# A change to a kernel

A Trainium2 kernel in raw Bass. Each change is traced through the code before it is run; then its result is given, and at the end why.

## The inputs

The reference program's inputs, by name, type and shape:

~~~text
r_dense_features: float32 [512, 128]
ids: int32 [512, 26]
tbl_0: float32 [1000, 128]
tbl_1: float32 [12500, 128]
tbl_2: float32 [1000, 128]
tbl_3: float32 [12500, 128]
tbl_4: float32 [1000, 128]
tbl_5: float32 [1250, 128]
tbl_6: float32 [12500, 128]
tbl_7: float32 [12500, 128]
tbl_8: float32 [125000, 128]
tbl_9: float32 [12500, 128]
tbl_10: float32 [12500, 128]
tbl_11: float32 [12500, 128]
tbl_12: float32 [1250, 128]
tbl_13: float32 [1000, 128]
tbl_14: float32 [1250, 128]
tbl_15: float32 [12500, 128]
tbl_16: float32 [1000, 128]
tbl_17: float32 [1000, 128]
tbl_18: float32 [12500, 128]
tbl_19: float32 [1250, 128]
tbl_20: float32 [1000, 128]
tbl_21: float32 [1000, 128]
tbl_22: float32 [1000, 128]
tbl_23: float32 [1000, 128]
tbl_24: float32 [1000, 128]
tbl_25: float32 [1000, 128]
W_top1: float32 [607, 512]
b_top1: float32 [512]
W_top2: float32 [512, 256]
b_top2: float32 [256]
W_top3: float32 [256, 1]
~~~

## The kernel

This version passes the check below. Lines that stand in the diff are not repeated here, as marked.

~~~python
from contextlib import ExitStack
import concourse.bass as bass
from concourse import mybir
B = 512
D = 128
VOCAB = [1000, 12500, 1000, 12500, 1000, 1250, 12500, 12500, 125000, 12500, 12500, 12500, 1250, 1000,
         1250, 12500, 1000, 1000, 12500, 1250, 1000, 1000, 1000, 1000, 1000, 1000]
NT = len(VOCAB)
F = NT + 1
P = 128
T = B // P
QS = 32
SLOTS = P // 4
# ... lines 14 to 43 stand in the diff
    ITEMS += [("hot", _i)] + AFTER_HOT[_i]
ITEMS += [("group", _t, _g) for _t in range(1, T) for _g in range(NG)]
BANKS, _turned = [], 0
# ... lines 47 to 61 stand in the diff
    return ITEMS.index(("hot", i)) + 1
def zs_done(t, c):
    if t < T - 1:
        return len(WHOLE) * (t + 1)
    return len(WHOLE) * t + PIECES_READ[c]
def pair_rows():
    rows = []
    for f in range(F):
        for k in range(1, SHIFTS + 1):
# ... lines 71 to 77 stand in the diff
    with ExitStack() as ctx:
        def sb(name, shape, dt=fp32):
            return ctx.enter_context(nc.sbuf_tensor(name, shape, dt))
        def pb(name, shape):
            return ctx.enter_context(nc.psum_tensor(name, shape, fp32))
        def sem(name):
# ... lines 84 to 100 stand in the diff
        idle = sb("idle", [P, 512], bf16)
        zs = sb("zs", [P, ZROWS * QS])
        flat = sb("flat", [P, PAIRS])
        pairs = sb("pairs", [KP, PC, P])
# ... lines 105 to 134 stand in the diff
        s_lo = sem("s_lo")
        s_onehot = sem("s_onehot")
        s_tr = sem("s_tr")
        s_act = sem("s_act")
        s_dve = sem("s_dve")
        s_gram = sem("s_gram")
        s_zs = sem("s_zs")
        s_flat = sem("s_flat")
        s_pt = sem("s_pt")
        s_pairs = sem("s_pairs")
        s_pairs_dve = sem("s_pairs_dve")
        s_l1 = sem("s_l1")
# ... lines 147 to 195 stand in the diff
            kind, *which = ITEMS[n]
# ... lines 197 to 236 stand in the diff
                    copy_here(item)
# ... lines 238 to 245 stand in the diff
                    z = bass.AP(z.tensor, z.offset + shift + c * PF * (QS + 1), [z.ap[0], [QS + 1, (end - c) * PF], [shift, SHIFTS]])
                    act.wait_ge(s_zs, zs_done(t, end - 1))
                    if t:
                        act.wait_ge(s_pt, t)
# ... lines 250 to 262 stand in the diff
                else:
# ... lines 264 to 303 stand in the diff
                if i:
# ... lines 305 to 322 stand in the diff
                    without_first(i, 1)
                    compare(i, range(HR))
                for h, half in enumerate(HALVES):
                    dve.wait_ge(s_mid, 2 * i + h + 1)
# ... lines 327 to 372 stand in the diff
            def bank_free(n):
                if BANKS[n] in BANKS[:n]:
                    last = max(m for m in range(n) if BANKS[m] == BANKS[n])
# ... lines 376 to 388 stand in the diff
                        if k % (HR // 2) == 0:
# ... lines 390 to 396 stand in the diff
                pe.wait_ge(s_dense, 16)
                for t in range(T):
                    last = nc.tensor.transpose(p_tr[0][:, t * P : (t + 1) * P], dense_rows[:, t, :], eye)
                last.then_inc(s_tr, 1)
# ... lines 401 to 420 stand in the diff
            pe.wait_ge(s_small, 16)
            for i in range(HOT):
                pick_hot(i)
                for kind, *which in AFTER_HOT[i]:
                    if kind == "dense":
# ... lines 426 to 515 stand in the diff
    from concourse.bass_utils import run_bass_kernel_spmd as run
    nc = bacc.Bacc("TRN2", target_bir_lowering=False, num_devices=1)
    arrays = {}
    def given(name, a):
        a = np.ascontiguousarray(a)
        arrays[name] = a
        return nc.dram_tensor(name, a.shape, mybir.dt.from_np(a.dtype), kind="ExternalInput").ap()
    w1 = np.asarray(inputs["W_top1"])
# ... lines 524 to 531 stand in the diff
        given("hot_ids", np.asarray(inputs["ids"])[:, HOT_TABLES].T),
# ... lines 533 to 540 stand in the diff
~~~

## The check

Each version is built for the chip and then run in the instruction-level simulator with its race detector on. The run must end, and the outputs must be finite and agree with the reference within bounds. A version can fail by a data race, a semaphore race, a deadlock, NaN or inf, wrong values, a read of memory that it has not written, or a refusal by the build. The simulator fills memory that was never written with NaN and refuses most reads of bytes that still belong to an earlier tile. The race detector takes semaphore waits and drains, with what follows from them, as order. Queue order serves between TensorE's matmuls and transposes, except in the row-tile case below; on another engine it does not order a compute instruction's write after an earlier compute instruction's read, whatever the distance. It also counts as data races, when nothing orders them, two engines on one PSUM bank and 32-partition quadrant, reads included; two matmuls from different row tiles of one tiling mode into one bank and quadrant; and two Pool instructions in which different Q7 cores both read or both write the same 16 partitions, the cores being counted from each operand's start partition. A wait on an engine's compute instruction covers its earlier compute instructions. Most reads of SBUF or PSUM bytes last written under another tensor's name are refused, padding included.

## Change 1, to the kernel above

~~~diff
--- before.py
+++ after.py
@@ -14,30 +14,33 @@
 H1, H2 = 512, 256
 N1, N2 = H1 // P, H2 // P
 WARM = 12
-HOT_FROM = [0, 0, 0, 0, 0, 0, 0, 3]
-HOT = len(HOT_FROM)
+HOT = 9
 HOT_ROWS = min(VOCAB)
 HR = 8
 HP = HOT_ROWS // HR
 HALVES = [slice(0, HR // 2), slice(HR // 2, HR)]
+HA = HP // 16 * 16
+RAWS = 3
+LANDED = 32
 HOT_TABLES = [i for i in range(NT) if VOCAB[i] == HOT_ROWS][:HOT]
 TABLES = HOT_TABLES + [i for i in range(NT) if i not in HOT_TABLES]
 FEATURES = [0] + [1 + i for i in TABLES]
-NG = 6
-FIRST_GATHERED = [sum(t >= start for start in HOT_FROM) for t in range(T)]
-STARTS = [[first, first + 4, first + 8, first + 12, first + 16, NT - 1, NT] for first in FIRST_GATHERED]
-GROUPS = [[range(starts[g], starts[g + 1]) for g in range(NG)] for starts in STARTS]
+GATHERED = NT - HOT
+GROUPS = [range(a, min(a + 4, NT)) for a in range(HOT, NT, 4)]
+NG = len(GROUPS)
 SHIFTS = (F - 1) // 2
 ZROWS = F + SHIFTS
 PAIRS = F * SHIFTS
 PC = 3
 KP = PAIRS // PC
 PF = F // PC
+GRAM_PARTS = 8
+PART = SLOTS // GRAM_PARTS
 WHOLE = [(0, F, 0), (F, ZROWS, 0)]
 SECOND_END = 2 * PF + SHIFTS
 PIECES = [(0, PF, 0), (PF + 1, F, PF + 1), (F, SECOND_END, 0), (SECOND_END, ZROWS, SECOND_END - F)]
 PIECES_READ = [1, 3, 4]
-TURNS = [1, 2, 3, 3, 4, 5]
+TURNS = [1, 2, 4, 5, 6, 7]
 AFTER_HOT = [[("dense",)] * (_i == 0) + [("group", 0, _g) for _g in range(NG) if TURNS[_g] == _i] for _i in range(HOT)]
 ITEMS = []
 for _i in range(HOT):
@@ -47,15 +50,12 @@
 for _item in ITEMS:
     BANKS.append(2 + _item[1] % 2 if _item[0] == "hot" else _turned % 2)
     _turned += _item[0] != "hot"
-FILL = [[(0,), (1,), (2, 3), (4,), (), (), (5,)]] + [[(), (0,), (1, 2), (3,), (), (), (4, 5)]] * (T - 3)
-FILL += [[(), (0,), (1, 2), (), (3,), (4, 5), ()], [()] * 7]
-BY_VECTOR = [(), (2, 3, 5)] + [(1, 2, 5)] * (T - 2)
-EYE, HOT_ROW, W3, B1, B2 = 0, P, P + HR, P + HR + N2, P + HR + N2 + N1
-PACKED = B2 + N2
+BY_VECTOR = [(), (1, 3), (1, 3), (1, 3)]
+FILL = [[(0, 1), (2, 3), (4,), ()], [(), (0, 1, 2), (3, 4), ()], [(), (0, 1), (2,), (3, 4)]]
+EYE, HOT_ROW, B1 = 0, P, P + HR
+PACKED = B1 + N1
 def by_vector(item):
     return item[0] == "group" and item[2] in BY_VECTOR[item[1]]
-def hot_columns(i):
-    return slice(HOT_FROM[i] * P, B)
 def copies(n, vector):
     return sum(by_vector(x) == vector for x in ITEMS[: n + 1])
 def hot_done(i):
@@ -71,7 +71,7 @@
             lo, hi = sorted((FEATURES[f], FEATURES[(f + k) % F]))
             rows.append(D + lo * F - lo * (lo + 1) // 2 + hi - lo - 1)
     return rows
-def build(nc, dense, ids, hot_ids, tables, w1, w2, packed, out):
+def build(nc, dense, ids, hot_ids, tables, w1, w2, b2, w3, packed, out, ids_half):
     fp32, bf16, fp16, i32 = mybir.dt.float32, mybir.dt.bfloat16, mybir.dt.float16, mybir.dt.int32
     ALU = mybir.AluOpType
     ACT = mybir.ActivationFunctionType
@@ -84,17 +84,18 @@
             return ctx.enter_context(nc.semaphore(name))
         idx = sb("idx", [P, T, NT], i32)
         dense_rows = sb("dense_rows", [P, T, D])
-        rows = sb("rows", [P, T, NT - FIRST_GATHERED[0], D])
+        rows = sb("rows", [P, T, GATHERED, D])
         xt = sb("xt", [D, T, P, F])
+        xd = sb("xd", [D, T, P])
         small = sb("small", [P, PACKED])
         eye = small[:, EYE : EYE + P]
         hot_row = small[0:HP, HOT_ROW : HOT_ROW + HR]
-        w3s = small[:, W3 : W3 + N2]
         b1s = small[:, B1 : B1 + N1]
-        b2s = small[:, B2 : B2 + N2]
-        ids32 = [sb(f"ids32{i}", [HP, B], i32) for i in range(2)]
-        idb = [sb(f"idb{i}", [HP, B], fp16) for i in range(2)]
-        raw = [sb(f"raw{i}", [HP, HR, D]) for i in range(2)]
+        ids32 = sb("ids32", [P, B], i32)
+        ids_rows = sb("ids_rows", [HOT, B], i32)
+        ids16 = sb("ids16", [HOT, B], fp16)
+        idb = sb("idb", [P, HOT, B], fp16)
+        raw = [sb(f"raw{i}", [HP, HR, D]) for i in range(RAWS)]
         rest = sb("rest", [HP, HR, D])
         parts = [sb(f"parts{i}", [HP, 3, HR, D], bf16) for i in range(2)]
         onehot = [sb(f"onehot{i}", [HP, HR, B], bf16) for i in range(2)]
@@ -105,30 +106,39 @@
         w1s = sb("w1s", [P, 2 + PC, H1])
         w1d = sb("w1d", [P, H1])
         w2s = sb("w2s", [P, N1, H2])
+        ones = sb("ones", [1, P])
+        b2s = sb("b2s", [1, H2])
+        w3s = sb("w3s", [P, H2])
         h1 = sb("h1", [P, N1, P])
-        h2 = sb("h2", [P, N2, P])
-        y = sb("y", [1, B])
+        weighted = sb("weighted", [P, H2])
+        y = sb("y", [P, T])
         p_tr = [pb(f"p_tr{i}", [P, 512]) for i in range(2)]
         p_gram = pb("p_gram", [P, SLOTS * QS])
         p_pair = pb("p_pair", [P, 512])
         p_h1 = [pb(f"p_h1{i}", [P, 512]) for i in range(2)]
         p_h2 = pb("p_h2", [P, 512])
-        p_h2s = [p_h2[:, 0:P], p_pair[:, 3 * P : 4 * P]]
         p_items = p_tr + p_h1
         p_last_pairs = [p_pair, p_tr[0], p_tr[1]]
         s_ids = sem("s_ids")
-        s_hot_ids = [sem(f"s_hot_ids{i}") for i in range(2)]
+        s_first_ids = sem("s_first_ids")
+        s_ids_rows = sem("s_ids_rows")
+        s_ids16 = sem("s_ids16")
+        s_ids_half = sem("s_ids_half")
+        s_idb = [sem(f"s_idb{i}") for i in range(3)]
+        s_first_idb = sem("s_first_idb")
         s_dense = sem("s_dense")
         s_small = sem("s_small")
-        s_w1 = sem("s_w1")
+        s_w1d_in = sem("s_w1d_in")
+        s_w1p = sem("s_w1p")
         s_w2 = sem("s_w2")
-        s_raw = [sem(f"s_raw{i}") for i in range(2)]
+        s_w3 = sem("s_w3")
+        s_first_raw = [sem(f"s_first_raw{h}") for h in range(2)]
+        s_raw = [sem(f"s_raw{i}") for i in range(RAWS)]
         s_rows = [[sem(f"s_rows{t}_{g}") for g in range(NG)] for t in range(T)]
         s_idle = sem("s_idle")
+        s_ones = sem("s_ones")
         s_clear = sem("s_clear")
         s_w1d = sem("s_w1d")
-        s_idb0 = sem("s_idb0")
-        s_idb = sem("s_idb")
         s_hi = sem("s_hi")
         s_rest = sem("s_rest")
         s_mid = sem("s_mid")
@@ -147,49 +157,59 @@
         s_h1a = sem("s_h1a")
         s_h1b = sem("s_h1b")
         s_l2 = sem("s_l2")
-        s_h2a = sem("s_h2a")
-        s_h2b = sem("s_h2b")
-        s_l3 = sem("s_l3")
         s_y = sem("s_y")
         s_out = sem("s_out")
         block = ctx.enter_context(nc.Block())
+        def raw_landed(i):
+            return s_raw[i % RAWS], LANDED * (i // RAWS + (i % RAWS != 0))
         @block.sync
         def _(sp):
             def load_hot(i):
                 table = tables[HOT_TABLES[i]].rearrange("(p k) d -> p k d", k=HR)
-                sp.dma_start(raw[i % 2][:, :, :], table).then_inc(s_raw[i % 2], 16)
-            def load_ids(i):
-                sp.dma_start(ids32[i % 2][:, :], hot_ids[i : i + 1, :].to_broadcast([HP, B])).then_inc(s_hot_ids[i % 2], 16)
+                for part in (slice(0, HA), slice(HA, HP)):
+                    sp.dma_start(raw[i % RAWS][part, :, :], table[part, :, :]).then_inc(s_raw[i % RAWS], 16)
+            def spread_ids(a, b):
+                rows_of = bass.AP(ids_half.tensor, ids_half.offset + a * B, [[0, P], [B, b - a], [1, B]])
+                return sp.dma_start(idb[:, a:b, :], rows_of)
             sp.dma_start(idx[:, :, :], ids.rearrange("(t p) f -> p t f", p=P)).then_inc(s_ids, 16)
-            load_ids(0)
-            load_hot(0)
-            load_ids(1)
+            first = tables[HOT_TABLES[0]].rearrange("(p k) d -> p k d", k=HR)
+            for h, half in enumerate(HALVES):
+                for part in (slice(0, HA), slice(HA, HP)):
+                    sp.dma_start(raw[0][part, half, :], first[part, half, :]).then_inc(s_first_raw[h], 16)
+            sp.wait_ge(s_ids16, 1)
+            sp.dma_start(ids_half, ids16[:, :]).then_inc(s_ids_half, 16)
             load_hot(1)
+            sp.wait_ge(s_ids_half, 16)
+            spread_ids(1, 2).then_inc(s_idb[0], 16)
             sp.dma_start(dense_rows[:, :, :], dense.rearrange("(t p) d -> p t d", p=P)).then_inc(s_dense, 16)
-            for i in range(2, HOT):
-                if i == 2:
-                    sp.wait_ge(s_idb0, 1)
-                else:
-                    sp.wait_ge(s_idb, i - 2)
-                load_ids(i)
-                sp.wait_ge(s_hi, 2 * (i - 1))
-                sp.wait_ge(s_rest, 2 * (i - 1))
+            spread_ids(2, 4).then_inc(s_idb[1], 16)
+            load_hot(2)
+            spread_ids(4, HOT).then_inc(s_idb[2], 16)
+            w1_pairs = w1[2 * D :, :].rearrange("(c p) n -> p c n", p=KP)
+            w2_rows = w2.rearrange("(k p) n -> p k n", p=P)
+            for i in range(RAWS, HOT):
+                sp.wait_ge(s_hi, 2 * (i - RAWS + 1))
+                sp.wait_ge(s_rest, 2 * (i - RAWS + 1))
                 load_hot(i)
-                if i == 2:
-                    sp.dma_start(w1s[:, 0:2, :], w1[0 : 2 * D, :].rearrange("(k p) n -> p k n", p=D)).then_inc(s_w1, 16)
-                    sp.dma_start(w1s[0:KP, 2 : 2 + PC, :], w1[2 * D :, :].rearrange("(c p) n -> p c n", p=KP)).then_inc(s_w1, 16)
-                    sp.dma_start(w2s[:, :, :], w2.rearrange("(k p) n -> p k n", p=P)).then_inc(s_w2, 16)
-            sp.wait_ge(s_y, T)
-            sp.dma_start(out.rearrange("b o -> o b"), y[:, :]).then_inc(s_out, 16)
-            sp.wait_ge(s_out, 16)
+                if i == RAWS:
+                    sp.dma_start(w1s[:, 0:2, :], w1[0 : 2 * D, :].rearrange("(k p) n -> p k n", p=D)).then_inc(s_w1d_in, 16)
+                elif i <= RAWS + PC:
+                    c = i - RAWS - 1
+                    sp.dma_start(w1s[0:KP, 2 + c, :], w1_pairs[:, c, :]).then_inc(s_w1p, 16)
+                elif i == RAWS + PC + 1:
+                    sp.dma_start(w2s[:, :, :], w2_rows).then_inc(s_w2, 16)
+            for t in range(T):
+                sp.wait_ge(s_y, t + 1)
+                sp.dma_start(out[t * P : (t + 1) * P, :], y[:, t : t + 1]).then_inc(s_out, 16)
+            sp.wait_ge(s_out, 16 * T)
         @block.gpsimd
         def _(pool):
             pool.wait_ge(s_ids, 16)
             for t in range(T):
                 for g in range(NG):
-                    for j in GROUPS[t][g]:
+                    for j in GROUPS[g]:
                         pool.indirect_dma_start(
-                            rows[:, t, j - FIRST_GATHERED[0], :], None, tables[TABLES[j]],
+                            rows[:, t, j - HOT, :], None, tables[TABLES[j]],
                             bass.IndirectOffsetOnAxis(ap=idx[:, t, j : j + 1], axis=0),
                         ).then_inc(s_rows[t][g], 16)
         def copy_out(copy, n):
@@ -197,40 +217,43 @@
             bank = p_items[BANKS[n]]
             if kind == "group":
                 t, g = which
-                size, f = len(GROUPS[t][g]), 1 + GROUPS[t][g][0]
+                size, f = len(GROUPS[g]), 1 + GROUPS[g][0]
                 dst = xt[:, t, :, f : f + size].rearrange("d b f -> d f b")
                 return copy(dst, bank[:, 0 : size * P].rearrange("d (f b) -> d f b", f=size))
-            f, t0 = (1 + which[0], HOT_FROM[which[0]]) if which else (0, 0)
-            return copy(xt[:, t0:, :, f], bank[:, t0 * P :].rearrange("d (t b) -> d t b", b=P))
+            f = 1 + which[0] if which else 0
+            return copy(xt[:, :, :, f], bank[:, :].rearrange("d (t b) -> d t b", b=P))
         @block.scalar
         def _(act):
+            act.dma_start(ids_rows[:, :], hot_ids).then_inc(s_ids_rows, 16)
+            act.dma_start(ids32[:, :], hot_ids[0:1, :].to_broadcast([P, B])).then_inc(s_first_ids, 16)
             act.dma_start(small[:, :], packed).then_inc(s_small, 16)
             def copy_here(item):
                 n = ITEMS.index(item)
                 if not by_vector(item):
                     act.wait_ge(s_tr, n + 1)
+                    if item == ("dense",):
+                        nc.scalar.copy(xd[:, :, :], p_items[BANKS[n]][:, :].rearrange("d (t b) -> d t b", b=P))
                     copy_out(nc.scalar.copy, n).then_inc(s_act, 1)
-            def ids_out(i):
-                act.wait_ge(s_hot_ids[i % 2], 16 * (i // 2 + 1))
-                if i >= 2:
-                    act.wait_ge(s_onehot, HR * (i - 1))
-                nc.scalar.copy(idb[i % 2][:, hot_columns(i)], ids32[i % 2][:, hot_columns(i)]).then_inc(s_idb, 1)
             def first_part(i):
-                act.wait_ge(s_raw[i % 2], 16 * (i // 2 + 1))
+                if i:
+                    act.wait_ge(*raw_landed(i))
                 if i >= 2:
                     act.wait_ge(s_tr, hot_done(i - 2))
-                for half in HALVES:
-                    nc.scalar.copy(parts[i % 2][:, 0, half, :], raw[i % 2][:, half, :]).then_inc(s_hi, 1)
+                for h, half in enumerate(HALVES):
+                    if i == 0:
+                        act.wait_ge(s_first_raw[h], LANDED)
+                    nc.scalar.copy(parts[i % 2][:, 0, half, :], raw[i % RAWS][:, half, :]).then_inc(s_hi, 1)
             def second_part(i):
                 for h, half in enumerate(HALVES):
                     act.wait_ge(s_rest, 2 * i + h + 1)
                     nc.scalar.copy(parts[i % 2][:, 1, half, :], rest[:, half, :]).then_inc(s_mid, 1)
             first_part(0)
+            act.dma_start(w3s[:, :], w3.to_broadcast([P, H2])).then_inc(s_w3, 16)
+            act.dma_start(b2s[:, :], b2).then_inc(s_w3, 16)
             second_part(0)
             for i in range(HOT):
                 if i + 1 < HOT:
                     first_part(i + 1)
-                    ids_out(i + 1)
                     second_part(i + 1)
                 copy_here(("hot", i))
                 for item in AFTER_HOT[i]:
@@ -238,8 +261,9 @@
             act.wait_ge(s_small, 16)
             for t in range(T):
                 def fill(step):
-                    for g in FILL[t][step]:
-                        copy_here(("group", t + 1, g))
+                    if t < T - 1:
+                        for g in FILL[t][step]:
+                            copy_here(("group", t + 1, g))
                 def pick(c, end):
                     z = zs[:, :]
                     shift = 1 if t == T - 1 and c == 0 else QS
@@ -250,13 +274,13 @@
                     once = flat[:, c * KP : end * KP].rearrange("p (f k) -> p f k", k=SHIFTS)
                     nc.scalar.copy(once, z).then_inc(s_flat, 1)
                 fill(0)
-                fill(1)
                 if t < T - 1:
                     pick(0, PC)
-                    fill(2)
+                fill(1)
+                if t:
+                    act.wait_ge(s_l1, 2 * t)
+                if t < T - 1:
                     act.wait_ge(s_pt, t + 1)
-                    if t:
-                        act.wait_ge(s_l1, 2 * t)
                     for a, b in ((0, 1), (1, PC)):
                         turned = p_pair[0:KP, a * P : b * P].rearrange("p (c b) -> p c b", b=P)
                         nc.scalar.copy(pairs[:, a:b, :], turned).then_inc(s_pairs, 1)
@@ -264,40 +288,37 @@
                     def pairs_out(c):
                         act.wait_ge(s_pt, t + c + 1)
                         nc.scalar.copy(pairs[:, c, :], p_last_pairs[c][0:KP, 0:P]).then_inc(s_pairs, 1)
-                    act.wait_ge(s_l1, 2 * t)
                     pick(0, 1)
                     pairs_out(0)
                     pick(1, 2)
                     pick(2, 3)
                     pairs_out(2)
-                fill(3)
+                fill(2)
                 act.wait_ge(s_l1, 2 * t + 1)
                 if t:
-                    act.wait_ge(s_l2, 2 * t)
+                    act.wait_ge(s_l2, t)
                 for n in range(N1 // 2):
                     nc.scalar.activation(h1[:, n, :], p_h1[0][:, n * P : (n + 1) * P], ACT.Relu,
                                          bias=b1s[:, n : n + 1]).then_inc(s_h1a, 1)
-                fill(4)
-                fill(5)
-                act.wait_ge(s_l2, 2 * t + 1)
-                if t:
-                    act.wait_ge(s_l3, t)
-                nc.scalar.activation(h2[:, 0, :], p_h2s[0], ACT.Relu, bias=b2s[:, 0:1]).then_inc(s_h2a, 1)
-                fill(6)
+                fill(3)
         @block.vector
         def _(dve):
             nc.vector.memset(idle[:, :], 0.0).then_inc(s_idle, 1)
+            nc.vector.memset(ones[:, :], 1.0).then_inc(s_ones, 1)
+            dve.wait_ge(s_ids_rows, 16)
+            nc.vector.tensor_copy(ids16[:, :], ids_rows[:, :]).then_inc(s_ids16, 1)
+            dve.wait_ge(s_first_ids, 16)
+            nc.vector.tensor_copy(idb[0:HP, 0, :], ids32[0:HP, :]).then_inc(s_first_idb, 1)
             dve.wait_ge(s_small, 16)
             def compare(i, ks):
-                if i:
-                    dve.wait_ge(s_idb, i)
-                else:
-                    dve.wait_ge(s_idb0, 1)
+                if i == 0:
+                    dve.wait_ge(s_first_idb, 1)
+                else:
+                    dve.wait_ge(s_idb[(i > 1) + (i > 3)], 16)
                 if i >= 2:
                     dve.wait_ge(s_tr, hot_done(i - 2))
-                cols = hot_columns(i)
                 for k in ks:
-                    nc.vector.tensor_scalar(onehot[i % 2][:, k, cols], idb[i % 2][:, cols], hot_row[:, k : k + 1], None,
+                    nc.vector.tensor_scalar(onehot[i % 2][:, k, :], idb[0:HP, i, :], hot_row[:, k : k + 1], None,
                                             ALU.is_equal).then_inc(s_onehot, 1)
             def without_first(i, h):
                 dve.wait_ge(s_hi, 2 * i + h + 1)
@@ -305,18 +326,17 @@
                     dve.wait_ge(s_mid, 2 * i)
                     dve.wait_ge(s_lo, 2 * i)
                 half = HALVES[h]
-                nc.vector.tensor_sub(rest[:, half, :], raw[i % 2][:, half, :], parts[i % 2][:, 0, half, :]).then_inc(s_rest, 1)
-            dve.wait_ge(s_hot_ids[0], 16)
-            nc.vector.tensor_copy(idb[0][:, :], ids32[0][:, :]).then_inc(s_idb0, 1)
+                nc.vector.tensor_sub(rest[:, half, :], raw[i % RAWS][:, half, :], parts[i % 2][:, 0, half, :]).then_inc(s_rest, 1)
             for i in range(HOT):
                 if i == HOT // 2:
                     nc.vector.memset(p_gram[:, :], 0.0).then_inc(s_clear, 1)
-                    dve.wait_ge(s_w1, 32)
+                if i == HOT - 2:
+                    dve.wait_ge(s_w1d_in, 16)
                     nc.vector.tensor_add(w1d[:, :], w1s[:, 0, :], w1s[:, 1, :]).then_inc(s_w1d, 1)
                 if i == 0:
-                    compare(i, range(HR - 2))
+                    compare(i, range(HR // 2))
                     without_first(i, 0)
-                    compare(i, range(HR - 2, HR))
+                    compare(i, range(HR // 2, HR))
                     without_first(i, 1)
                 else:
                     without_first(i, 0)
@@ -327,46 +347,45 @@
                     dve.wait_ge(s_rest, 2 * i + h + 1)
                     nc.vector.tensor_sub(parts[i % 2][:, 2, half, :], rest[:, half, :], parts[i % 2][:, 1, half, :]).then_inc(s_lo, 1)
             def results_out(t):
-                row = y[:, t * P : (t + 1) * P].rearrange("o (s q) -> o q s", q=4)
-                dve.wait_ge(s_l3, t + 1)
-                nc.vector.tensor_copy(row, p_h2[0:1, N2 * P : (N2 + 1) * P].rearrange("o (q s) -> o q s", q=4)).then_inc(s_y, 1)
+                dve.wait_ge(s_l2, t + 1)
+                nc.vector.scalar_tensor_tensor(weighted[:, :], p_h2[:, 0:H2], 0.0, w3s[:, :], ALU.max, ALU.mult,
+                                               accum_out=y[:, t : t + 1]).then_inc(s_y, 1)
             for t in range(T):
                 def fill(step):
-                    for g in FILL[t][step]:
-                        item = ("group", t + 1, g)
-                        n = ITEMS.index(item)
-                        if by_vector(item):
-                            dve.wait_ge(s_tr, n + 1)
-                            copy_out(nc.vector.tensor_copy, n).then_inc(s_dve, 1)
+                    if t < T - 1:
+                        for g in FILL[t][step]:
+                            item = ("group", t + 1, g)
+                            n = ITEMS.index(item)
+                            if by_vector(item):
+                                dve.wait_ge(s_tr, n + 1)
+                                copy_out(nc.vector.tensor_copy, n).then_inc(s_dve, 1)
                 z = zs[:, :].rearrange("p (g f) -> p g f", f=QS)
                 gram = p_gram[:, :].rearrange("p (s g) -> p g s", g=QS)
+                fill(0)
+                if t == T - 1:
+                    results_out(t - 1)
                 dve.wait_ge(s_gram, t + 1)
                 if t:
                     dve.wait_ge(s_flat, t)
                 for a, b, g in WHOLE if t < T - 1 else PIECES:
                     nc.vector.transpose(z[:, a:b, :], gram[:, g : g + b - a, :]).then_inc(s_zs, 1)
-                if t == T - 1:
+                if t == 0:
+                    dve.wait_ge(s_w3, 32)
+                elif t < T - 1:
+                    results_out(t - 1)
+                else:
                     dve.wait_ge(s_pt, t + 2)
                     dve.wait_ge(s_l1, 2 * t)
                     nc.vector.tensor_copy(pairs[:, 1, :], p_last_pairs[1][0:KP, 0:P]).then_inc(s_pairs_dve, 1)
-                    results_out(t - 1)
-                for step in (0, 1, 2, 3):
-                    fill(step)
+                fill(1)
+                fill(2)
                 dve.wait_ge(s_l1, 2 * t + 2)
                 if t:
-                    dve.wait_ge(s_l2, 2 * t)
+                    dve.wait_ge(s_l2, t)
                 for n in range(N1 // 2, N1):
                     nc.vector.tensor_scalar(h1[:, n, :], p_h1[1][:, (n - 2) * P : (n - 1) * P], b1s[:, n : n + 1], 0.0,
                                             ALU.add, ALU.max).then_inc(s_h1b, 1)
-                fill(4)
-                fill(5)
-                dve.wait_ge(s_l2, 2 * t + 2)
-                if t:
-                    dve.wait_ge(s_l3, t)
-                nc.vector.tensor_scalar(h2[:, 1, :], p_h2s[1], b2s[:, 1:2], 0.0, ALU.add, ALU.max).then_inc(s_h2b, 1)
-                fill(6)
-                if t < T - 2:
-                    results_out(t)
+                fill(3)
             results_out(T - 1)
         @block.tensor
         def _(pe):
@@ -376,13 +395,12 @@
                     vector = by_vector(ITEMS[last])
                     pe.wait_ge(s_dve if vector else s_act, copies(last, vector))
             def features_copied(t):
-                n = max(ITEMS.index(("group", t, NG - 1)), *(ITEMS.index(("hot", i)) for i in range(HOT) if HOT_FROM[i] <= t))
+                n = max(ITEMS.index(("group", t, NG - 1)), ITEMS.index(("hot", HOT - 1)))
                 pe.wait_ge(s_act, copies(n, False))
                 if copies(n, True):
                     pe.wait_ge(s_dve, copies(n, True))
             def pick_hot(i):
                 n = ITEMS.index(("hot", i))
-                cols = hot_columns(i)
                 bank_free(n)
                 for j, made in enumerate((s_hi, s_mid, s_lo)):
                     for k in range(HR):
@@ -390,7 +408,7 @@
                             pe.wait_ge(made, 2 * i + 1 + k // (HR // 2))
                         if j == 0:
                             pe.wait_ge(s_onehot, HR * i + k + 1)
-                        last = nc.tensor.matmul(p_items[BANKS[n]][:, cols], parts[i % 2][:, j, k, :], onehot[i % 2][:, k, cols],
+                        last = nc.tensor.matmul(p_items[BANKS[n]][:, :], parts[i % 2][:, j, k, :], onehot[i % 2][:, k, :],
                                                 start=j == k == 0, stop=j == 2 and k == HR - 1)
                 last.then_inc(s_tr, 1)
             def turn_dense():
@@ -401,20 +419,56 @@
             def turn_group(t, g):
                 n = ITEMS.index(("group", t, g))
                 bank_free(n)
-                pe.wait_ge(s_rows[t][g], 16 * len(GROUPS[t][g]))
-                for m, j in enumerate(GROUPS[t][g]):
-                    last = nc.tensor.transpose(p_items[BANKS[n]][:, m * P : (m + 1) * P], rows[:, t, j - FIRST_GATHERED[0], :], eye)
+                pe.wait_ge(s_rows[t][g], 16 * len(GROUPS[g]))
+                for m, j in enumerate(GROUPS[g]):
+                    last = nc.tensor.transpose(p_items[BANKS[n]][:, m * P : (m + 1) * P], rows[:, t, j - HOT, :], eye)
                 last.then_inc(s_tr, 1)
-            def layer1(t, k, outputs=range(N1)):
-                for n in outputs:
-                    if k == 0:
-                        w, x = w1d[:, n * P : (n + 1) * P], xt[:, t, :, 0].rearrange("d (s q) -> d q s", q=4)
+            def gram(t, part):
+                if part == 0:
+                    features_copied(t)
+                    if t:
+                        pe.wait_ge(s_zs, zs_done(t - 1, PC - 1))
                     else:
-                        w, x = w1s[0:KP, 1 + k, n * P : (n + 1) * P], pairs[:, k - 1, :]
-                    last = nc.tensor.matmul(p_h1[n // 2][:, n % 2 * P : (n % 2 + 1) * P], w, x, start=k == 0 and n % 2 == 0, stop=k == PC,
-                                            skip_group_check=True)
-                    if k == PC and n % 2:
-                        last.then_inc(s_l1, 1)
+                        pe.wait_ge(s_clear, 1)
+                for s in range(part * PART, (part + 1) * PART):
+                    for q in range(4):
+                        x = xt[:, t, q * SLOTS + s, :]
+                        last = nc.tensor.matmul(p_gram[q * QS : q * QS + F, s * QS : s * QS + F], x, x, start=True, stop=True)
+                if part == GRAM_PARTS - 1:
+                    last.then_inc(s_gram, 1)
+            def layer1_dense(t):
+                if t:
+                    pe.wait_ge(s_h1a, 2 * t)
+                    pe.wait_ge(s_h1b, 2 * t)
+                else:
+                    pe.wait_ge(s_w1d, 1)
+                for n in range(N1):
+                    nc.tensor.matmul(p_h1[n // 2][:, n % 2 * P : (n % 2 + 1) * P], w1d[:, n * P : (n + 1) * P], xd[:, t, :],
+                                     start=n % 2 == 0, stop=False, skip_group_check=True)
+            def turn_pairs(t, c, bank):
+                pe.wait_ge(s_flat, t + (c + 1 if t == T - 1 else 1))
+                return nc.tensor.transpose(bank, flat[:, c * KP : (c + 1) * KP], eye)
+            def layer1(n, c):
+                last = nc.tensor.matmul(p_h1[n // 2][:, n % 2 * P : (n % 2 + 1) * P], w1s[0:KP, 2 + c, n * P : (n + 1) * P],
+                                        pairs[:, c, :], start=False, stop=c == PC - 1, skip_group_check=True)
+                if c == PC - 1 and n % 2:
+                    last.then_inc(s_l1, 1)
+            def layer2_bias(t):
+                if t == 0:
+                    pe.wait_ge(s_w2, 16)
+                    pe.wait_ge(s_w3, 32)
+                    pe.wait_ge(s_ones, 1)
+                else:
+                    pe.wait_ge(s_y, t)
+                nc.tensor.matmul(p_h2[:, 0:H2], ones[:, :], b2s[:, :], start=True, stop=False)
+            def layer2(t, k):
+                if k < N1 // 2:
+                    pe.wait_ge(s_h1a, 2 * t + k + 1)
+                else:
+                    pe.wait_ge(s_h1b, 2 * t + k - 1)
+                last = nc.tensor.matmul(p_h2[:, 0:H2], h1[:, k, :], w2s[:, k, :], start=False, stop=k == N1 - 1)
+                if k == N1 - 1:
+                    last.then_inc(s_l2, 1)
             pe.wait_ge(s_idle, 1)
             for _ in range(WARM):
                 nc.tensor.matmul(p_h1[0][:, :], idle[:, 0:P], idle[:, :], start=True, stop=True)
@@ -426,90 +480,85 @@
                         turn_dense()
                     else:
                         turn_group(*which)
-            def turn_pairs(c, bank):
-                return nc.tensor.transpose(bank[0:KP, :], flat[:, c * KP : (c + 1) * KP], eye)
-            def layer3(t):
-                for k, made in enumerate((s_h2a, s_h2b)):
-                    pe.wait_ge(made, t + 1)
-                    last = nc.tensor.matmul(p_h2[0:1, N2 * P : (N2 + 1) * P], w3s[:, k : k + 1], h2[:, k, :],
-                                            start=k == 0, stop=k == N2 - 1)
-                last.then_inc(s_l3, 1)
             for t in range(T):
                 def fill(step):
-                    for g in FILL[t][step]:
-                        turn_group(t + 1, g)
-                fill(0)
-                features_copied(t)
-                if t:
-                    pe.wait_ge(s_zs, zs_done(t - 1, PC - 1))
-                else:
-                    pe.wait_ge(s_clear, 1)
-                for s in range(SLOTS):
-                    for q in range(4):
-                        x = xt[:, t, 4 * s + q, :]
-                        last = nc.tensor.matmul(p_gram[q * QS : q * QS + F, s * QS : s * QS + F], x, x, start=True, stop=True)
-                last.then_inc(s_gram, 1)
-                if t:
-                    pe.wait_ge(s_h1a, 2 * t)
-                    pe.wait_ge(s_h1b, 2 * t)
-                else:
-                    pe.wait_ge(s_w1d, 1)
-                    pe.wait_ge(s_act, copies(ITEMS.index(("hot", HOT - 1)), False))
-                fill(1)
-                layer1(t, 0)
-                fill(2)
-                if t:
+                    if t < T - 1:
+                        for g in FILL[t][step]:
+                            turn_group(t + 1, g)
+                if t == 0:
+                    for part in range(GRAM_PARTS):
+                        gram(0, part)
+                        if part == GRAM_PARTS // 4:
+                            fill(0)
+                    layer1_dense(0)
+                    fill(1)
+                else:
+                    if t == T - 1:
+                        layer2(t - 1, 2)
+                        layer2(t - 1, 3)
+                        for part in range(GRAM_PARTS // 2):
+                            gram(t, part)
+                        layer1_dense(t)
+                        for part in range(GRAM_PARTS // 2, GRAM_PARTS):
+                            gram(t, part)
+                        layer2_bias(t)
+                    else:
+                        layer2(t - 1, 2)
+                        layer2(t - 1, 3)
+                        layer1_dense(t)
+                        fill(1)
+                if t < T - 1:
+                    if t:
+                        pe.wait_ge(s_pairs, 2 * t)
+                    for c in range(PC):
+                        last = turn_pairs(t, c, p_pair[0:KP, c * P : (c + 1) * P])
+                    last.then_inc(s_pt, 1)
+                    fill(2)
+                    ahead = t + 1 < T - 1
+                    if t == 0:
+                        pe.wait_ge(s_w1p, 16 * PC)
+                    pe.wait_ge(s_pairs, 2 * t + 1)
+                    for n in range(N1):
+                        layer1(n, 0)
+                        if ahead and n == 1:
+                            gram(t + 1, 0)
+                    pe.wait_ge(s_pairs, 2 * t + 2)
+                    for n in range(N1):
+                        if ahead:
+                            gram(t + 1, n + 1)
+                        for c in range(1, PC):
+                            layer1(n, c)
+                    fill(3)
+                    if ahead:
+                        gram(t + 1, 5)
+                    layer2_bias(t)
+                    layer2(t, 0)
+                    if ahead:
+                        gram(t + 1, 6)
+                    layer2(t, 1)
+                    if ahead:
+                        gram(t + 1, 7)
+                else:
                     pe.wait_ge(s_pairs, 2 * t)
-                pe.wait_ge(s_flat, t + 1)
-                if t < T - 1:
-                    for c in range(PC):
-                        last = turn_pairs(c, p_pair[:, c * P : (c + 1) * P])
-                    last.then_inc(s_pt, 1)
-                    fill(3)
+                    turn_pairs(t, 0, p_last_pairs[0][0:KP, 0:P]).then_inc(s_pt, 1)
                     pe.wait_ge(s_pairs, 2 * t + 1)
-                    layer1(t, 1)
+                    layer1(0, 0)
+                    turn_pairs(t, 1, p_last_pairs[1][0:KP, 0:P]).then_inc(s_pt, 1)
+                    layer1(1, 0)
+                    turn_pairs(t, 2, p_last_pairs[2][0:KP, 0:P]).then_inc(s_pt, 1)
+                    layer1(2, 0)
+                    layer1(3, 0)
+                    pe.wait_ge(s_pairs_dve, 1)
+                    for n in range(N1):
+                        layer1(n, 1)
                     pe.wait_ge(s_pairs, 2 * t + 2)
-                else:
-                    turn_pairs(0, p_last_pairs[0][:, 0:P]).then_inc(s_pt, 1)
-                    layer3(t - 1)
-                    pe.wait_ge(s_pairs, 2 * t + 1)
-                    layer1(t, 1, [0])
-                    pe.wait_ge(s_flat, t + 2)
-                    turn_pairs(1, p_last_pairs[1][:, 0:P]).then_inc(s_pt, 1)
-                    layer1(t, 1, [1])
-                    pe.wait_ge(s_flat, t + 3)
-                    turn_pairs(2, p_last_pairs[2][:, 0:P]).then_inc(s_pt, 1)
-                    layer1(t, 1, range(2, N1))
-                for n in range(N1):
-                    for c in range(1, PC):
-                        if t == T - 1 and n == 0:
-                            if c == 1:
-                                pe.wait_ge(s_pairs_dve, 1)
-                            else:
-                                pe.wait_ge(s_pairs, 2 * t + c)
-                        layer1(t, 1 + c, [n])
-                fill(4)
-                if t == 0:
-                    pe.wait_ge(s_w2, 16)
-                else:
-                    pe.wait_ge(s_y, t)
-                def layer2(k, n):
-                    return nc.tensor.matmul(p_h2s[n], w2s[:, k, n * P : (n + 1) * P], h1[:, k, :], start=k == 0, stop=k == N1 - 1)
-                for k in range(N1 // 2):
-                    pe.wait_ge(s_h1a, 2 * t + k + 1)
-                    for n in range(N2):
-                        layer2(k, n)
-                fill(5)
-                for n in range(N2):
-                    for k in range(N1 // 2, N1):
-                        if n == 0:
-                            pe.wait_ge(s_h1b, 2 * t + k - 1)
-                        last = layer2(k, n)
-                    last.then_inc(s_l2, 1)
-                fill(6)
-                if t < T - 2:
-                    layer3(t)
-            layer3(T - 1)
+                    layer1(0, 2)
+                    layer1(1, 2)
+                    layer1(2, 2)
+                    layer2(t, 0)
+                    layer1(3, 2)
+                    for k in range(1, N1):
+                        layer2(t, k)
 def kernel(**inputs):
     import numpy as np
     import concourse.bacc as bacc
@@ -524,8 +573,7 @@
     order = list(range(D)) + list(range(w1.shape[0] - D, w1.shape[0])) + pair_rows()
     rows = np.zeros((P, HR), np.float32)
     rows[:HP] = np.arange(HOT_ROWS).reshape(HP, HR)
-    by_tile = [np.asarray(inputs[x]).reshape(-1, P).T for x in ("W_top3", "b_top1", "b_top2")]
-    packed = np.concatenate([np.eye(P, dtype=np.float32), rows] + by_tile, axis=1)
+    packed = np.concatenate([np.eye(P, dtype=np.float32), rows, np.asarray(inputs["b_top1"]).reshape(N1, P).T], axis=1)
     args = [
         given("dense", inputs["r_dense_features"]),
         given("ids_", np.asarray(inputs["ids"])[:, TABLES]),
@@ -533,8 +581,11 @@
         [given(f"table{i}", inputs[f"tbl_{i}"]) for i in range(NT)],
         given("w1", w1[order]),
         given("w2", inputs["W_top2"]),
+        given("b2", np.asarray(inputs["b_top2"]).reshape(1, H2)),
+        given("w3", np.asarray(inputs["W_top3"]).reshape(1, H2)),
         given("packed", packed),
         nc.dram_tensor("out", (B, 1), mybir.dt.float32, kind="ExternalOutput").ap(),
+        nc.dram_tensor("ids_half", (HOT, B), mybir.dt.float16).ap(),
     ]
     build(nc, *args)
     return run(nc, [arrays], core_ids=[0]).results[0]["out"]
~~~

### Trace

1. Hunks, in order.
- Constants: HOT 8→9, every hot table spans all columns. HA=112, RAWS=3, LANDED=32, new GROUPS, GRAM_PARTS, TURNS, FILL, BY_VECTOR and packed layout.
- Buffers: `xd`, `ids_rows`, `ids16`, `idb` for all tables, three `raw`, `ones`, row-shaped `b2s` and `w3s`, `weighted`, `y` [P,T]. `h2` and its semaphores go.
- SP: split hot loads, ids through DRAM `ids_half`, split weight loads, one output DMA per t.
- Pool: group indices only.
- ACT: ids copies and h2 go, `xd` copy and two DMAs come, order changes.
- DVE: ids conversion, `results_out` with `accum_out`, new order.
- PE: Gram matmuls in eight parts and one batch tile ahead, layer 2 transposed with a K=1 bias matmul, layer 3 gone.
- Host: packed, b2, w3, ids_half.

2. Constants. VOCAB holds 1000 twelve times, so nine hot tables exist. GATHERED=17 and groups are 9–12, 13–16, 17–20, 21–24, 25, so NG=5. TURNS has six entries but only 1,2,4,5,6 are indexed. Each FILL row covers 0–4 once. `rows[..., j - HOT, :]` runs 0..16 of 17. The last group writes feature 26 of 27. Indices fit.

3. Space in SBUF per partition, in bytes: rows 34816, xt 55296, idb 9216, raw 12288, parts 12288, onehot 16384, w1s 10240, zs 5120, and the rest bring about 185.7 KB, against about 208 KiB usable. PSUM: p_tr 2, p_gram 2, p_pair, p_h1 2, p_h2 make 8 banks.

4. Hot loads. `raw_landed` gives i=1: slot 1, 32; i=3: slot 0, 32*(1+0)=32, since table 0 used `s_first_raw`; i=4: 64; i=8: slot 2, 96. Each load adds 2*16. Can two loads of one slot mix? `sp.wait_ge(s_hi, 2 * (i - RAWS + 1))` follows ACT's wait on the older load, and `s_rest` covers DVE's read. i=3 waits 2, which is table 0 finished. Closed.

5. Ids. ACT loads `ids_rows`; DVE waits 16 and converts to fp16 (values below 1000, exact below 2048). SP waits `s_ids16`, stores, waits `s_ids_half` 16, then reads the DRAM rows back. The Trainium skill's DMA page says queue order does not order dependent DMAs and the completion semaphore does; that wait is present. `(i > 1) + (i > 3)` picks semaphore 0 for i=1, 1 for 2–3, 2 for 4–8, matching the spreads (1,2), (2,4), (4,9). Row 0 comes from ids32 under `s_first_idb`. `idb` is never reused, so the dropped `s_onehot` wait guarded nothing that remains.

6. Weights in the SP loop: i=3 dense rows, i=4,5,6 the three chunks, i=7 w2; all below 9. DVE needs `s_w1d_in` at i=7, and SP's i=3 depends only on table 0. PE waits `s_w1p` 48, the full sum. No cycle.

7. First phase on PE. Items go hot0, dense, hot1, g0, hot2, g1, hot3, hot4, g2, and so on. ACT in trip i waits for `hot_done(i-1)`, and everything earlier in those banks was copied in previous trips. The dense item does the `xd` copy first and increments on the following copy; a wait on that covers both reads of the bank and the write of `xd`. `layer1_dense(0)` follows `gram(0, 0)`, whose `features_copied(0)` waits for all ACT copies through hot8, freeing p_h1 too.

8. Sample order. Gram now uses `q * SLOTS + s`. Row quadrant q, slot s, after DVE's 32×32 transpose, becomes partition 32q+s: natural order. `xd[:, t, :]` is natural too, so pairs and dense agree. Layer 2 puts samples on partitions and `y[:, t]` goes to `out[t*P:(t+1)*P]`. Rows and columns 27–31 of p_gram stay zero from the memset under `s_clear`.

9. Does gram one tile ahead collide? At t=0, `gram(1, 0)` waits `s_zs` 2, DVE's two whole transposes of tile 0. It also waits for the copy of group (1,4), made by ACT in `fill(2)`. PE turned that group before this point, and ACT reaches it after both pair copies, which need only `s_pt` 1. DVE's (1,3) follows only `s_w3`. No cycle. At t=1, gram(2) waits `s_zs` 4; DVE's transposes need `s_gram` 2, incremented by gram(1,7) at the end of t=0. At t=3, gram waits 6. Closed.

10. Fills at t=1: PE turns (2,0),(2,1),(2,2). (2,2) shares a bank with (2,0), so it needs ACT's copy, which follows pick, which follows `s_zs` 4. DVE then waits `results_out(0)` on `s_l2` 1, issued by `layer2(0, 3)` before those fills. (2,3) needs DVE's (2,1), placed in DVE's `fill(1)`. At t=2, (3,3),(3,4) are turned in `fill(3)` after layer 1; ACT and DVE copy them after their h1 halves, and (3,1),(3,2) were copied earlier. Order holds.

11. Layer 1. `start=n % 2 == 0` in `layer1_dense`: n=0 clears the bank's bits, n=1 overwrites its clear columns, and later ones accumulate, as the skill's PSUM page describes. `s_l1` rises by two per t, first after n=1, when p_h1[0] is complete; ACT reads it while PE writes p_h1[1]. The next `layer1_dense(t)` waits h1a and h1b 2t. Pairs are overwritten after `s_l1` 2t; p_pair is rewritten after `s_pairs` 2t.

12. Last tile. ACT pick 0 gives `s_flat` 4; PE turns (s_pt 4), ACT copies (s_pairs 7), picks 5 and 6; DVE waits s_pt 5 and ACT 6. PE waits 7, then `s_pairs_dve`, then 8. The p_tr banks were freed by `features_copied(3)`. `layer2(t, 0)` before `layer1(3, 2)` needs h1a 7, whose `s_l1` 7 came from `layer1(1, 2)`. No cycle.

13. Layer 2 and p_h2. Bias(t) waits `s_y` t. results_out(0) runs in DVE t=1, (1) in t=2, (2) at the start of t=3, each after an `s_l2` that PE issues at the start of that t, before the bias. The overwrites of `weighted` are ordered by s_y, bias, s_l2. The group in p_h2 stays open while other banks use start, and those clear only their own banks. b2s, ones and w3s are waited for (`s_w3` 32, `s_ones` 1).

14. Is the K=1 bias matmul a row-tile clash? It starts at row 0, as the K=128 matmuls do. The collision condition concerns different row tiles of one tiling mode; there is only one such narrow tile, so the condition is not met.

15. `scalar_tensor_tensor` has one PSUM tensor and one SBUF tensor, both from partition 0: within the one-PSUM-input rule. max with 0, times w3, summed, equals relu and dot. The Trainium skill does not say how this instruction starts its accumulator, a residual uncertainty. Output DMAs wait t+1 and read separate columns; 64 closes.

16. Weighing. No cycle, unguarded reuse or unwritten read was found. The riskiest new access is PE writing p_gram a tile ahead while DVE may still read it; `pe.wait_ge(s_zs, zs_done(t - 1, PC - 1))` closes it. Smaller risks are the K=1 matmul and the accumulator output. The forecast is a pass.

Verdict before the run: it passes the check (chance of passing: 82 in 100).

### Result

The version passed the check.

## Why change 1 passed

A near version failed with a data race:

~~~text
PsumBankConflict: PSUM bank conflict (core 0): PE WRITE(p_h10) and the earlier Activation READ(p_h10) both use PSUM bank 5, partitions 0-31, and nothing orders them: the earlier instruction is Activation instruction #64 and engine PE is only synchronized with Activation instructions through #63.
Prior Instruction I-435 : ACT Activation wait:S[s_l1]>=1 out=[dt.float32@h1_set:[[512, 128], [1, 128]]] in=[dt.float32@p_h10_set:[[512, 128], [1, 128]], dt.float32@small_set+136:[[140, 128], [1, 1]], 1, 0] func=ActivationFunctionType.Relu  update:S[s_h1a]++1
[cut]
~~~

From that version to this one:

~~~diff
--- before.py
+++ after.py
@@ -279,5 +279,5 @@
                 fill(1)
                 if t:
-                    act.wait_ge(s_l1, N1 * t)
+                    act.wait_ge(s_l1, 2 * t)
                 if t < T - 1:
                     act.wait_ge(s_pt, t + 1)
@@ -295,8 +295,8 @@
                     pairs_out(2)
                 fill(2)
+                act.wait_ge(s_l1, 2 * t + 1)
+                if t:
+                    act.wait_ge(s_l2, t)
                 for n in range(N1 // 2):
-                    act.wait_ge(s_l1, N1 * t + n + 1)
-                    if t:
-                        act.wait_ge(s_l2, t)
                     nc.scalar.activation(h1[:, n, :], p_h1[0][:, n * P : (n + 1) * P], ACT.Relu,
                                          bias=b1s[:, n : n + 1]).then_inc(s_h1a, 1)
@@ -376,12 +376,12 @@
                 else:
                     dve.wait_ge(s_pt, t + 2)
-                    dve.wait_ge(s_l1, N1 * t)
+                    dve.wait_ge(s_l1, 2 * t)
                     nc.vector.tensor_copy(pairs[:, 1, :], p_last_pairs[1][0:KP, 0:P]).then_inc(s_pairs_dve, 1)
                 fill(1)
                 fill(2)
+                dve.wait_ge(s_l1, 2 * t + 2)
+                if t:
+                    dve.wait_ge(s_l2, t)
                 for n in range(N1 // 2, N1):
-                    dve.wait_ge(s_l1, N1 * t + n + 1)
-                    if t:
-                        dve.wait_ge(s_l2, t)
                     nc.vector.tensor_scalar(h1[:, n, :], p_h1[1][:, (n - 2) * P : (n - 1) * P], b1s[:, n : n + 1], 0.0,
                                             ALU.add, ALU.max).then_inc(s_h1b, 1)
@@ -452,5 +452,5 @@
                 last = nc.tensor.matmul(p_h1[n // 2][:, n % 2 * P : (n % 2 + 1) * P], w1s[0:KP, 2 + c, n * P : (n + 1) * P],
                                         pairs[:, c, :], start=False, stop=c == PC - 1, skip_group_check=True)
-                if c == PC - 1:
+                if c == PC - 1 and n % 2:
                     last.then_inc(s_l1, 1)
             def layer2_bias(t):
~~~

The place where the near version broke is the hand-over of `p_h1`. Each of its two PSUM banks holds two outputs n, 128 columns each. ACT reads `p_h1[0]` while PE goes on with layer 1. `if c == PC - 1 and n % 2:` increments `s_l1` only after the second n of a bank, so `act.wait_ge(s_l1, 2 * t + 1)` passes when PE has finished that bank for this t. PE is then at n=2 and 3, in `p_h1[1]`. DVE's `2 * t + 2` does the same there. The next write, in `layer1_dense`, waits for `s_h1a` and `s_h1b`.

The near version incremented after every n, and ACT waited `N1 * t + n + 1`. The message shows that wait as `S[s_l1]>=1`: t=0, n=0, a read of columns 0–127 of bank 5. PE's unordered write of `p_h10` is likely a `layer1(1, c)` matmul, in columns 128–255 of the same bank; the message cuts off its details. Disjoint columns do not help: the message and the Trainium skill's PSUM page count by bank and 32-partition quadrant.

The trace in hindsight. The forecast was right, and step 11 decided it: "first after n=1, when p_h1[0] is complete". Step 16 ranked the `p_gram` reuse above it; that access closes as well.

False in step 6: "depends only on table 0"; SP has also passed `s_ids16` and `s_ids_half`. False in step 9: "which need only `s_pt` 1"; ACT also passes `s_zs` 2 and the `s_tr` waits of its fills first. False in step 9: "DVE's (1,3) follows only `s_w3`"; it also follows (1,1), `s_gram` 1, both transposes and its own `s_tr` wait. All of these are met earlier, so no cycle arises. False in step 1: "two DMAs come"; the diff adds four to ACT's queue, for `ids_rows`, `ids32`, `w3s` and `b2s`.

The pass settles, for the check, the doubts over the K=1 matmul (step 14) and the accumulator (step 15); on a chip, not run.

To carry over. When a change moves semaphore increments on matmuls whose outputs share a PSUM bank, check that the reader's count is reached only after PE's last write to that bank and quadrant in the round, not just to the columns read, or that PE waits for the reader before its next write there.
